# A change to a kernel

A Trainium2 kernel in raw Bass. Each change is traced through the code before it is run; then its result is given, and at the end why.

## The inputs

The reference program's inputs, by name, type and shape:

~~~text
x: float32 [4, 1024, 1024]
fside_BxSxS_0: float32 [4, 1024, 1024]
cond_512: float32 [4, 256]
L0_cond_w: float32 [1024]
L0_cond_u: float32 [1024]
L0_ffn_workspace: float32 [16, 1024]
L0_ffn_compete_w: float32 [16, 1024]
L0_ffn_compete_b: float32 [16]
L0_ffn_write_w: float32 [1024, 1024]
L0_ffn_write_b: float32 [1024]
L0_ffn_in_proj_w: float32 [3072, 1024]
L0_ffn_in_proj_b: float32 [3072]
L0_ffn_out_proj_w: float32 [1024, 1024]
L0_ffn_out_proj_b: float32 [1024]
L0_ffn_ig_w: float32 [1, 1024]
L0_ffn_ig_b: float32 [1]
L0_ffn_norm_pre_w: float32 [1024]
L0_ffn_norm_post_w: float32 [1024]
~~~

## The kernel

This version passes the check below. Parts that the changes do not touch are left out, as marked.

~~~python
import concourse.bass as bass
from concourse import mybir
from contextlib import ExitStack
fp32 = mybir.dt.float32
bf16 = mybir.dt.bfloat16
ALU = mybir.AluOpType
ACT = mybir.ActivationFunctionType
AXX = mybir.AxisListType.X
AXXY = mybir.AxisListType.XY
P = 128
B, T, C = 4, 1024, 1024
TD = 256
S, K = 16, 4
H = C // 64
NC = C // P
# ... lines 16 to 18 left out
HP = H // 2
Q = 4
TQ = T // Q
# ... lines 22 to 26 left out
def wait(eng, sem, count):
    if not (isinstance(count, int) and count <= 0):
        eng.wait_ge(sem, count)
# ... lines 30 to 40 left out
def build(nc, xT, kT, x, cond, w_cols, u_cols, work_t, cw_cols, npre_cols, npost_cols, cb_col, wr_T, wr_b, wq, wk_T,
          wv_T, bq_cols, bk_cols, bv_cols, wo_T, wo_b, npost, out):
    with ExitStack() as ctx:
        def sb(name, shape, dt=fp32):
            return ctx.enter_context(nc.sbuf_tensor(name, shape, dt))
        def sem(name):
            return ctx.enter_context(nc.semaphore(name))
# ... lines 48 to 50 left out
        xn_d = [nc.dram_tensor(f"x{t}_natural_scratch", [2 * B * T, C // 2], fp32).ap() for t in range(2)]
        rows_in = [sem(f"rows_in_{k}") for k in range(K)]
        xn_out = [[[sem(f"x{t}_natural_out_{pr}_{p}") for p in range(2)] for pr in range(2)] for t in range(2)]
        fold_ps, top_ok, idx_ok, sel_ok, e4_ok, w4_ok, xb_ok = (
            sem(v) for v in ("fold_ps", "top", "index", "sel", "e4", "w4", "Xb"))
# ... lines 56 to 78 left out
        def cut(at, n):
            return work[:, at:at + n]
# ... lines 81 to 88 left out
        weights = {"wr": (wr_T, [W0[:, 1024 * a:1024 * a + 1024] for a in range(8)]),
# ... lines 90 to 93 left out
        w_in = [[sem(f"weights_in_{i}_{a}") for a in range(8)] for i in range(3)]
        w_place = {"wr": 0, "wk": 1, "wv": 2, "wq": 0, "wo": 1}
        w_count = {"wr": (16, 48), "wk": (16, 48), "wv": (16, 32), "wq": (32, 64), "wo": (32, 64)}
        early = [(v, a) for v in ("wr", "wk", "wv") for a in range(8)]
        def send_weights(sp, v, a):
            sp.dma_start(weights[v][1][a], weights[v][0][:, a, :]).then_inc(w_in[w_place[v]][a], 16)
        def natural_stored(eng, t, m):
            if m >= 0:
                eng.wait_ge(xn_out[t][m // 16][m % 2], 16 * (m % 16 // 2 + 1))
        banks = [ctx.enter_context(nc.psum_tensor(f"bank{i}", [P, 2 * 512], fp32)) for i in range(4)]
# ... lines 104 to 107 left out
        cin = sem("const_in")
        c_id = sem("const_ident")
        c_dve = sem("const_dve")
        c_act = sem("const_act")
        hc_base, hc_dup, hc_in = (sem(f"head_const_{v}") for v in ("base", "dup", "in"))
# ... lines 113 to 123 left out
        def constants_sp(sp):
            sp.dma_start(kbuf[0], kT[0, :, :]).then_inc(k_in[0], 16)
            sp.dma_start(condb.rearrange("p (b d) -> p b d", b=B),
                         cond.rearrange("(o b) d -> o b d", o=1).broadcast_to([P, B, TD])).then_inc(cin, 16)
# ... lines 128 to 134 left out
        def constants_pool(pool):
# ... lines 136 to 141 left out
            for q in range(Q):
                nc.gpsimd.affine_select(out=fold[:], in_=fold[:], compare_op=ALU.not_equal, fill=1.0,
                                        base=-32 * q, pattern=[[0, 2], [-1, S]], channel_multiplier=1).then_inc(c_id, 1)
                pool.wait_ge(c_id, 5 + q)
        def constants_dve(dve):
# ... lines 147 to 157 left out
            step(nc.vector.tensor_reduce(small[:, 0:4], condb.rearrange("p (b d) -> p b d", b=B), AXX, ALU.add))
            step(nc.vector.tensor_tensor(cwz[:, :, 0:S], cwraw.rearrange("p (c s) -> p c s", c=NC),
                                         nprec[:].rearrange("p (c o) -> p c o", o=1).broadcast_to([P, NC, S]),
                                         ALU.mult))
            dve.wait_ge(c_act, 3)
            step(nc.vector.tensor_scalar(small[:, 8:12], small[:, 4:8], 1.0, None, ALU.add))
            step(nc.vector.reciprocal(small[:, 12:16], small[:, 8:12]))
            step(nc.vector.tensor_scalar(small[:, 16:20], small[:, 12:16], 0.5, 0.5, ALU.mult, ALU.add))
            step(nc.vector.tensor_scalar(small[:, 20:24], small[:, 12:16], 0.2, 0.8, ALU.mult, ALU.add))
            half = small[:, 16:20].rearrange("p (b o) -> p b o", o=1).broadcast_to([P, B, NC])
            g4 = small[:, 20:24].rearrange("p (b o) -> p b o", o=1).broadcast_to([P, B, NC])
            step(nc.vector.tensor_tensor(decay[:].rearrange("p (b c) -> p b c", b=B),
                                         wcol[:].rearrange("p (b c) -> p b c", b=B), half, ALU.mult))
            step(nc.vector.tensor_tensor(decay_ps.rearrange("p (b c) -> p b c", b=B),
                                         wcol[:].rearrange("p (b c) -> p b c", b=B), half, ALU.mult))
            step(nc.vector.tensor_tensor(decay2, decay[:], decay_ps, ALU.mult))
            step(nc.vector.tensor_copy(gain[:], g4))
        def head_constants_dve(dve):
            dve.wait_ge(c_id, 4)
            for q in range(B):
                nc.vector.memset(base[32 * q:32 * q + 32, 1:2], 2.0 * T * q + 0.25).then_inc(hc_base, 1)
            quarters = ident[:].rearrange("p (q r) -> p q r", q=Q)
            nc.vector.tensor_reduce(base[:, 0:1], quarters[:, :, S:32], AXXY, ALU.add).then_inc(hc_base, 1)
            dve.wait_ge(hc_base, B + 1)
            nc.vector.tensor_tensor(base[:, 0:1], base[:, 0:1], base[:, 1:2], ALU.add).then_inc(hc_dup, 1)
            for h in range(2):
                nc.vector.tensor_copy(dup[:, :, h, :], quarters[:, :, 0:S]).then_inc(hc_dup, 1)
            nc.vector.tensor_reduce(sumq[:, 0:32], ident[:].rearrange("p (q r) -> p r q", q=Q), AXX, ALU.add)\
                .then_inc(hc_base, 1)
            dve.wait_ge(hc_base, B + 2)
            nc.vector.tensor_copy(sumq[:, 32:P].rearrange("p (q r) -> p q r", q=Q - 1),
                                  sumq[:, 0:32].rearrange("p (o r) -> p o r", o=1).broadcast_to([P, Q - 1, 32]))\
                .then_inc(hc_dup, 1)
        def constants_act(act):
# ... lines 192 to 194 left out
            nc.scalar.activation(wcol[:], wcol[:], ACT.Exp, scale=-1.0).then_inc(c_act, 1)
# ... lines 196 to 198 left out
            nc.scalar.activation(small[:, 4:8], small[:, 0:4], ACT.Exp, scale=-1.0).then_inc(c_act, 1)
        HT = T // 2
        ev, od = slice(0, HT), slice(HT, T)
# ... lines 202 to 210 left out
        lgacc = cut1(17408, B * TQ).rearrange("p (b t) -> p b t", b=B)
        ps_num, ps_den, ps_nat = banks[0], banks[1], banks[2]
        ps_lg, ps_ss = banks[3][:, 0:TQ], banks[3][:, TQ:2 * TQ]
        head_sems, tail_sems = {}, {}
        def stage_sem(held, name):
            if name not in held:
                held[name] = sem(name)
            return held[name]
        def fold_logits(done):
            for q in range(Q):
                for b in (2, 3):
                    last = nc.tensor.matmul(fold_to[32 * b:32 * b + 32, q * TQ:(q + 1) * TQ], dup[:, q, :, :],
                                            lgacc[:, b, :], start=True, stop=True, skip_group_check=True)
            last.then_inc(done, 1)
        fold_to, lgfold = banks[3], cut(48640, T)
        def pair_rows(pr):
            return slice(64 * pr, 64 * pr + 64)
# ... lines 228 to 230 left out
        def top_index(dve, t, pr, logit):
# ... lines 232 to 235 left out
            for rows, to in ((slice(0, 64), slice(0, 64)),) if pr == 0 else \
                    ((slice(64, 96), slice(0, 32)), (slice(96, P), slice(32, 64))):
                nc.vector.tensor_scalar(gidx[pr][to, :], idx8[rows, 0:K], 2.0, base[rows, 0:1], ALU.mult, ALU.add)\
                    .then_inc(idx_ok, 1)
            nc.vector.tensor_scalar(top8[h, 8:12], top8[h, 0:4], cbcol[h, :], None, ALU.add).then_inc(sel_ok, 1)
# ... lines 241 to 263 left out
        def sum_rows(dve, t, pr, k):
# ... lines 265 to 270 left out
            else:
                dve.wait_ge(xb_ok, 2 * K * t + K * pr + k)
                nc.vector.scalar_tensor_tensor(Xb[h, :], rowsG[k][h, :], top8[h, 8 + k:9 + k], Xb[h, :],
                                               ALU.mult, ALU.add).then_inc(xb_ok, 1)
        x0_out = sem("x0_out")
# ... lines 276 to 279 left out
        sumk_ok, den_ok, guard_ok, l2_ok = csem("sumk_ok"), csem("den_ok"), csem("guard_ok"), csem("l2_ok")
        s_ok, y_ok, euv_used, num_ok = csem("s_ok"), csem("y_ok"), csem("euv_used"), csem("num_ok")
        x0_ok, sq_ok, nat_ok, nat_ev = csem("x0_ok"), csem("sq_ok"), csem("nat_ok"), csem("nat_ev")
        lg_ok, lg_ev = csem("lg_ok"), csem("lg_ev")
        rln_ok, rstd_ok, fold_in = csem("rln_ok"), csem("rstd_ok"), csem("fold_in")
        CH = C // 2
        XbT, t1, tsum, natk, natv, wsT = (
            [cut(24576 + at + 256 * pr, 256) for pr in range(2)] for at in (0, 512, 1024, 1536, 2304, 2816))
# ... lines 288 to 298 stand in the diff
        obias = lgT
        xTb = [cut(36864 + 1024 * p, 1024).rearrange("p (c t) -> p c t", c=NC) for p in range(2)]
        xT_in = [sem("xT_in_even"), sem("xT_in_odd")]
        xr = [cut(45184 + 1024 * p, C) for p in range(2)]
        xr_in = [sem("xr_in_even"), sem("xr_in_odd")]
        xn_tiles = [v.rearrange("(m p h) c -> m p (h c)", m=NT, h=2) for v in xn_d]
        def load_x(sp, t, b, tc, m, p):
            if t == 0:
# ... lines 307 to 314 left out
        def head(t):
            h = Parts()
            def hsem(name):
                return stage_sem(head_sems, f"head_{name}")
            c_in, st_s = hsem("constants_in"), hsem("bias_out")
            sc_ps = stage_sem(tail_sems, "tail_scores_ps")
            xbt_ps, xbt_ok, wr_ps, t1_ok, t2_ok = (hsem(x) for x in ("XbT_ps", "XbT", "write_ps", "t1", "t2"))
            ssq_ok, ln_ok, rs_ok, ws_ok, wst_ps = (hsem(x) for x in ("ssq", "ln", "rstd", "ws", "wsT_ps"))
# ... lines 323 to 329 stand in the diff
            psW = [banks[2 * pr][:, 512:768] for pr in range(2)]
            psV, psVT = psW, [banks[2 * pr][:, 768:1024] for pr in range(2)]
            psQ = [banks[2 * pr][:, 768:769] for pr in range(2)]
            psC = banks[1][:, 0:256]
            def wait_weights(eng, v, a):
                eng.wait_ge(w_in[w_place[v]][a], w_count[v][t])
            def prod(i):
                return banks[(0, 3)[i % 2]]
# ... lines 338 to 348 stand in the diff
                                 .rearrange("(o c) -> o c", o=1).broadcast_to([32, TQ])).then_inc(c_in, 16)
            def sp_program(sp):
                for a in range(8):
                    sp.wait_ge(wr_ps, 8 + a + 1)
                    send_weights(sp, "wq", a)
                for a in range(8):
                    sp.wait_ge(kk_ps, 8 + a + 1)
                    send_weights(sp, "wo", a)
                sp.wait_ge(ob_zero, 1)
                sp.dma_start(obias[0:S, :], wo_b.rearrange("(o c) -> o c", o=1).broadcast_to([S, C])).then_inc(ob_in, 16)
                sp.wait_ge(sb_ok, 1)
                for g in range(2):
                    sp.dma_start(sb_d[:, 4 * g:4 * g + 4, :].rearrange("b j s -> j b s"),
                                 brows[::32, P * g:P * g + P].rearrange("j (b s) -> j b s", b=B))\
                        .then_inc(st_s, 16)
                for pr in range(2):
                    for p in range(2):
                        sp.wait_ge(xn_out[t][pr][p], 16 * 8)
                sp.wait_ge(x0_out if t == 0 else x1T_out, 16 * NT)
                sp.wait_ge(st_s, 32)
                sp.dma_start(sbias.rearrange("p b x -> p (b x)"),
                             sb_d.rearrange("(o b) h r -> o (b h r)", o=1).broadcast_to([P, B * HS]))\
                    .then_inc(bias_in, 16)
# ... lines 372 to 377 stand in the diff
                    for q in range(Q):
                        last = nc.tensor.matmul(
                            ps[32 * q:32 * q + 32, :], xT[:, c, :], weights[name][1][c][:, TQ * q:TQ * q + TQ],
                            start=(c == 0), stop=(c == NC - 1), skip_group_check=True)
                    last.then_inc(done, 1)
            def unfold(ps, src, done):
                for j in range(2):
                    last = nc.tensor.transpose(ps[:, j * P:(j + 1) * P], src[:, j * P:(j + 1) * P], ident[:])
                last.then_inc(done, 1)
            def pe_columns(pe, pr):
                pe.wait_ge(xb_ok, 2 * K * t + K * pr + K)
                for j in range(4):
                    last = nc.tensor.transpose(psX[pr][:, j * P:(j + 1) * P], Xb[:, j * P:(j + 1) * P], ident[:])
                last.then_inc(xbt_ps, 1)
            def pe_write(pe, pr, at, to):
                if at == 0:
                    pe.wait_ge(xbt_ok, 2 * pr + 2)
                project(pe, psW[pr], XbT[pr], "wr", wr_ps, at, to)
            def pe_program(pe):
# ... lines 397 to 405 left out
                def values(pr, at, to):
                    if at == 0:
                        pe.wait_ge(ln_ok, pr + 1)
                    project(pe, psV[pr], wsT[pr], "wv", vv_ps, at, to)
# ... lines 410 to 431 left out
                for hp in range(HP):
                    r0 = 32 * (hp % 4)
                    last = nc.tensor.matmul(psC[r0:r0 + 1, hp // 4 * P:(hp // 4 + 1) * P], bqc[:, hp:hp + 1],
                                            kkz[:, hp, :, :], start=True, stop=True, skip_group_check=True)
                last.then_inc(sb_ps, 1)
                values_turned(1)
                pe.wait_ge(vv_ok, 4)
                for hp in range(HP):
                    ps = prod(hp)
                    wait_product(pe, hp - 2)
                    wait_weights(pe, "wq", hp)
                    for c in range(NC):
                        last = nc.tensor.matmul(ps[:, c * P:(c + 1) * P],
                                                weights["wq"][1][hp][:, c * P:(c + 1) * P], kkz[:, hp, :, :],
                                                start=True, stop=True)
# ... lines 447 to 469 stand in the diff
                                            start=(c == 0), stop=(c == NC - 1))
                last.then_inc(sc_ps, 1)
            def copy_product(eng, copy, i):
                eng.wait_ge(prod_ps, i + 1)
                copy(Amat[:, :, i, :].rearrange("p b (c r) -> p b c r", c=NC),
                     prod(i)[:, :].rearrange("p (c b r) -> p b c r", c=NC, b=B))\
                    .then_inc(ev_d if i % 2 else ev_a, 1)
            def pool_program(pool, used):
# ... lines 478 to 484 left out
                nc.gpsimd.memset(obias[:], 0.0).then_inc(ob_zero, 1)
            def act_columns(act, pr):
                act.wait_ge(xbt_ps, pr + 1)
                for half in range(2):
                    nc.scalar.activation(
                        XbT[pr][:, 4 * half:4 * half + 4, :].rearrange("p j (b s) -> p j b s", b=2),
                        psX[pr].rearrange("p (j b h s) -> p j b h s", j=4, b=B, h=2)[:, :, 2 * pr:2 * pr + 2, half, :],
                        ACT.Copy).then_inc(xbt_ok, 1)
            def act_program(act):
                def norm(pr):
# ... lines 495 to 498 left out
                    nc.scalar.activation(q[:, 1:2], psQ[pr], ACT.Ln, bias=tiny[:, 2:3], scale=1.0 / C)\
                        .then_inc(ln_ok, 1)
                    act.wait_ge(ln_ok, pr + 1)
                    nc.scalar.activation(q[:, 2:3], q[:, 1:2], ACT.Exp, scale=-0.5).then_inc(rs_ok, 1)
                def keys(pr):
                    act.wait_ge(kk_ps, NC * (pr + 1))
                    act.wait_ge(rs_ok, pr + 1)
                    nc.scalar.activation(natk[pr], psK[pr], ACT.Copy, scale=hstat[:, 4 * pr + 2:4 * pr + 3])\
                        .then_inc(kn_ok, 1)
                def values(pr):
                    act.wait_ge(vv_ps, NC * (pr + 1))
                    nc.scalar.activation(natv[pr], psV[pr], ACT.Copy, scale=hstat[:, 4 * pr + 2:4 * pr + 3])\
                        .then_inc(vn_ok, 1)
                top_exp(act, t, 1)
                norm(0)
# ... lines 514 to 522 stand in the diff
                values(0)
                keys(1)
# ... lines 525 to 534 stand in the diff
                dve.wait_ge(c_in, 16 * Q)
                if t == 0:
                    dve.wait_ge(hc_in, 16 * 9)
                for pr in range(2):
                    nc.vector.tensor_tensor(t1[pr], wbb, ws[:, 0 if t == 0 else pr, :], ALU.add).then_inc(t1_ok, 1)
                top_weights(dve, t, 1)
                def written(pr):
                    dve.wait_ge(wr_ps, NC * (pr + 1))
                    dve.wait_ge(t1_ok, pr + 1)
                    nc.vector.tensor_tensor(tsum[pr], psW[pr], t1[pr], ALU.add).then_inc(t2_ok, 1)
                    dve.wait_ge(wst_ps, pr + 1)
                    nc.vector.tensor_tensor(wsT[pr].rearrange("p (q j) x -> p j q x", q=Q),
                                            psN[pr].rearrange("p (j q x) -> p j q x", j=2, q=Q),
                                            npostc[:].rearrange("p (q j o) -> p j q o", q=Q, o=1)
                                            .broadcast_to([P, 2, Q, 32]), ALU.mult).then_inc(wsT_ok, 1)
                    dve.wait_ge(rs_ok, pr + 1)
                    if pr == 0:
                        dve.wait_ge(t1_ok, 2)
                    nc.vector.scalar_tensor_tensor(ws[:, pr, :], tsum[pr], hstat[:, 4 * pr + 2:4 * pr + 3], npq,
                                                   ALU.mult, ALU.mult).then_inc(ws_ok, 1)
                def spread(pr, ps, z, bias, have, done):
                    dve.wait_ge(have, pr + 1)
# ... lines 557 to 566 stand in the diff
                for k in range(K):
# ... lines 568 to 574 stand in the diff
                spread(1, psKT, kkz, bkc, kt_ps, kk_ok)
                dve.wait_ge(sb_ps, 1)
                nc.vector.tensor_copy(brows[:, 0:2 * P], psC).then_inc(sb_ok, 1)
                spread(1, psVT, vvz, bvc, vt_ps, vv_ok)
# ... lines 579 to 589 stand in the diff
            return h
        def stage1(nexth):
            with nc.Block() as block:
                @block.sync
                def _(sp):
                    def store_natural(n):
                        b, c = n // NC, n % NC
                        wait(sp, nat_ev, n + 1)
                        rows = xn_d[0].rearrange("(b u p h) c -> b h p u c", b=B, u=NC, h=2)
                        sp.dma_start(rows[b, c // 4, :, :, c % 4 * P:c % 4 * P + P],
                                     nst[n % 2].rearrange("p (u c) -> p u c", u=NC)).then_inc(xn_out[0][n // 16][n % 2], 16)
                    constants_sp(sp)
                    for n in range(NT):
# ... lines 603 to 607 left out
                        if n == 3:
                            sp.dma_start(npb, npost.rearrange("(o c) -> o c", o=1).broadcast_to([P, C])).then_inc(hc_in, 16)
                            for q in range(Q):
                                quarter, part = slice(TQ * q, TQ * q + TQ), slice(32 * q, 32 * q + 32)
# ... lines 612 to 614 left out
                        if 4 <= n < 28:
                            send_weights(sp, *early[n - 4])
                        if 20 <= n < 24:
                            q = n - 20
                            wait(sp, lg_ev, 2)
                            for b in range(2):
                                for e in range(2):
                                    to = 32 * b + S * e
                                    sp.dma_start(lgfold[to:to + S, TQ * q:TQ * q + TQ], lgacc[32 * q:32 * q + S, b, :])\
# ... lines 624 to 640 left out
                def _(act):
                    nc.scalar.preload_act_table_set("natural_log_exp_and_others")
                    constants_act(act)
                    for i in range(NT + 3):
                        if i < NT:
# ... lines 646 to 652 left out
                            nc.scalar.activation(r, r, ACT.Exp, scale=-1.0).then_inc(er_raw, 1)
                        if 0 <= i - 3 < NT:
# ... lines 655 to 657 left out
                            nc.scalar.activation(nst[n % 2], ps_nat[:, :], ACT.Copy).then_inc(nat_ev, 1)
                            if n % NC == NC - 1:
                                wait(act, lg_ok, n + 1)
                                wait(act, lg_ev, n // NC)
                                nc.scalar.activation(rstd, ps_ss, ACT.Ln, bias=tiny[:, 2:3], scale=1.0 / C)\
                                    .then_inc(rln_ok, 1)
                                wait(act, rln_ok, n // NC + 1)
                                nc.scalar.activation(rstd, rstd, ACT.Exp, scale=-0.5).then_inc(rstd_ok, 1)
                        if 0 <= i - 2 < NT:
                            n = i - 2
                            wait(act, s_ok, n + 1)
                            nc.scalar.activation(den[n % 2], den[n % 2], ACT.Exp, scale=-1.0).then_inc(y_ok, 1)
                            if n == NT - 1:
                                top_exp(act, 0, 0)
                        if i < NT:
# ... lines 673 to 679 left out
                            nc.scalar.activation(diag[i % 2], ident[:], ACT.Copy, scale=decay[:, i:i + 1])\
# ... lines 681 to 699 left out
                def _(dve):
                    constants_dve(dve)
                    def half(dst, src, d, done, x, y):
                        nc.vector.scalar_tensor_tensor(dst[:, x], src[:, y], d, src[:, x], ALU.mult, ALU.add)\
                            .then_inc(done, 1)
                    def forward(v, d2, done):
                        nc.vector.tensor_tensor_scan(v[:, od], d2, v[:, od], 0.0, ALU.mult, ALU.add).then_inc(done, 1)
                    def backward(v, d2, done):
                        back = v[:, ev][:, ::-1]
                        nc.vector.tensor_tensor_scan(back, d2, back, 0.0, ALU.mult, ALU.add).then_inc(done, 1)
# ... lines 710 to 717 left out
                    for n in range(NT + 1):
# ... lines 719 to 746 left out
                        if n > 0:
# ... lines 748 to 752 left out
                            scale = gain[:].rearrange("p b c -> p (b c)")[:, n - 1:n]
# ... lines 754 to 773 left out
                def _(pool):
# ... lines 775 to 792 left out
                    for i in range(1, NT + 2):
# ... lines 794 to 796 left out
                        if i > 1:
# ... lines 798 to 801 left out
                            nc.gpsimd.tensor_tensor(den[n % 2], den[n % 2], rbuf[n % 3], ALU.add).then_inc(s_ok, 1)
# ... lines 803 to 808 left out
                def _(pe):
                    pe.wait_ge(c_id, 8)
                    def add(ps, w, v, at, start):
                        n = v.shape[-1]
                        return nc.tensor.matmul(ps[:, at:at + n], w, v, start=start, stop=not start,
                                                skip_group_check=True)
                    for n in range(NT + 1):
                        p = n % 2
                        if n > 0:
                            g = gfv[1 - p]
                            wait(pe, gfv_ok, 2 * n)
                            add(ps_num, ident[:], g[:, ev], 0, False)
                            add(ps_num, ident[:], g[:, od], HT, False)
                            add(ps_num, diag[1 - p], g[:, HT:T - 1], 1, False)
                            add(ps_num, diag[1 - p], g[:, 1:HT], HT, False).then_inc(num_ok, 1)
                        if n < NT:
# ... lines 825 to 827 left out
                            add(ps_den, ident[:], gfk[:, ev], 0, True)
                            add(ps_den, ident[:], gfk[:, od], HT, True)
                            add(ps_den, diag[p], gfk[:, HT:T - 1], 1, False)
                            add(ps_den, diag[p], gfk[:, 1:HT], HT, False).then_inc(sumk_ok, 1)
                        if n > 0:
                            wait(pe, x0_ok, n)
                            wait(pe, nat_ev, n - 1)
                            for tc in range(NC):
                                last = nc.tensor.transpose(ps_nat[:, tc * P:(tc + 1) * P], x0T[:, tc * P:(tc + 1) * P],
                                                           ident[:])
                            last.then_inc(nat_ok, 1)
                        if n < NT:
                            wait(pe, euv_ok, n + 1)
                            wait(pe, x0_ok, n)
                            add(ps_num, ident[:], euv[p][:, ev], 0, True)
                            add(ps_num, ident[:], euv[p][:, od], HT, True).then_inc(euv_used, 1)
                        if n > 0:
# ... lines 845 to 848 left out
                            for ps, w, v in ((ps_lg, cwz[:, c, :], x0T), (ps_ss, sumsq_w[:], den[1 - p])):
                                for q in range(Q):
                                    last = nc.tensor.matmul(ps[32 * q:32 * q + 32, :], w, v[:, q * TQ:(q + 1) * TQ],
                                                            start=(c == 0 and ps is ps_lg), stop=(c == NC - 1),
                                                            skip_group_check=True)
                            last.then_inc(lg_ok, 1)
                    pe.wait_ge(lg_ev, B)
# ... lines 856 to 860 left out
        x1s = [cut(38912 + 1024 * i, 1024) for i in (0, 1)]
        y = cut(40960, C)
        sc = [cut(41984 + 256 * i, 256) for i in (0, 1)]
        att, attT = cut(42496, 256), cut(42752, 256)
        x1T, lp = cut(43008, C), cut(44032, P)
        lognat = [cut(44160 + P * i, P).rearrange("p (b h s) -> p b h s", b=B, h=2) for i in range(NC)]
        xo = [cut(43008, C), cut(44032, C)]
        junk = cut(47232, 512).bitcast(bf16)
        stat = sb("stat", [P, 8])
        mx, den16 = sb("mx", [P, H]), sb("den16", [P, H])
        def tail(t, nexth):
            first = t == 0
# ... lines 873 to 881 left out
            if first:
# ... lines 883 to 891 left out
            ps_s = [banks[0][:, 0:256], banks[0][:, 512:768]]
            ps_at, ps_l = banks[1][:, 0:256], banks[1][:, 512:640]
            ps_l2, ps_lt = banks[1][:, 640:672], banks[1][:, 768:768 + P]
            ps_o, ps_x = banks[2], banks[3]
            rcp, mxp = (den16[:], mx[:]) if first else (banks[3][:, 512:528], banks[3][:, 528:544])
# ... lines 897 to 902 left out
            def turned_to(m):
                return ps_lt if m < NT else (banks[1][:, 0:P], banks[2][:, 0:P], banks[2][:, 512:512 + P])[m - NT]
            def tiles(eng, body, lag):
                if first:
                    for n in range(NT + lag):
                        body(n, n % 2)
                else:
                    over_tiles(eng, body, lag)
            with nc.Block() as block:
                @block.sync
                def _(sp):
                    def store(m, p):
                        if first:
# ... lines 916 to 919 left out
                        elif isinstance(m, int) and m == NT - 2:
                            sp.wait_ge(last_fin, 1)
                            sp.dma_start(out[m, :, :], x1s[p]).then_inc(x1_out[p], 16)
                        elif isinstance(m, int) and m == NT - 1:
                            for h in range(2):
                                half = slice(CH * h, CH * h + CH)
# ... lines 926 to 930 left out
                    def load_residual(m, p):
                        if not (isinstance(m, int) and m < 2):
                            wait(sp, y_ok, m - 1)
                            load_rows(sp, t, m, p)
                        if not first:
                            wait(sp, fin, m - 1)
                            sp.dma_start(xo[p], x[m, :, :]).then_inc(xo_in[p], 16)
                    def step(b, tc, m, p):
                        if not (isinstance(m, int) and m < 2):
                            wait(sp, sc_ps, m - 1)
                            load_x(sp, t, b, tc, m, p)
                        if exists(m - 4):
# ... lines 943 to 949 stand in the diff
                            for tc in range(NC):
                                step(b, tc, b * NC + tc, tc % 2)
                        else:
                            with sp.Fori(0, NC // 2) as j:
                                for p in range(2):
                                    step(b, j * 2 + p, j * 2 + (b * NC + p), p)
                    if first:
                        wait(sp, sc_ps, NT)
# ... lines 958 to 972 left out
                def _(pe):
                    def scores(m, p, part):
# ... lines 975 to 978 left out
                        for c in range(4 * part, 4 * part + 4):
                            last = nc.tensor.matmul(ps_s[p], xTb[p][:, c, :], Amat[:, i, :, c * 32:c * 32 + 32],
                                                    start=(c == 0), stop=(c == NC - 1))
                        if part == 1:
                            last.then_inc(sc_ps, 1)
                    def body(m, p):
                        if exists(m + 1):
                            scores(m + 1, 1 - p, 0)
                        if exists(m):
                            wait(pe, att_ok, m + 1)
                            wait(pe, at_ev, m)
                            for k in range(2):
                                last = nc.tensor.transpose(ps_at[:, k * P:(k + 1) * P], att[:, k * P:(k + 1) * P],
                                                           ident[:])
                            last.then_inc(at_ps, 1)
                        if first and turns(m) and m < NT:
                            logits_turned(m)
                            if m == NT - 1:
                                nexth.pe_columns(pe, 0)
                        if exists(m + 1):
                            scores(m + 1, 1 - p, 1)
                        if exists(m):
# ... lines 1001 to 1006 stand in the diff
                                    for k in range(2):
                                        last = nc.tensor.matmul(ps_o[:, cols], attT[:, k * P:(k + 1) * P],
                                                                Bmat[k][:, i, cols], start=(k == 0), stop=(k == 1),
                                                                skip_group_check=True)
                                    last.then_inc(last_o, 1)
                            else:
                                for k in range(2):
                                    for h in range(2):
                                        cols = slice(512 * h, 512 * h + 512)
                                        last = nc.tensor.matmul(ps_o[:, cols], attT[:, k * P:(k + 1) * P],
                                                                Bmat[k][:, i, cols], start=(k == 0), stop=(k == 1),
                                                                skip_group_check=True)
                                last.then_inc(o_ps, 1)
                        if first and exists(m - 2):
                            logits_of(m - 2)
                        if first and exists(m - 1):
                            columns_of(m - 1, 1 - p)
                        if first and exists(m - 2):
# ... lines 1025 to 1031 left out
                    def logits_of(n):
# ... lines 1033 to 1035 left out
                        for c in range(NC):
                            q = c % Q
                            last = nc.tensor.matmul(ps_l[32 * q:32 * q + 32, :], cwz[:, c, :],
                                                    (x1T if n < NT - 1 else y)[:, c * P:(c + 1) * P],
                                                    start=(c < Q), stop=(c >= Q), skip_group_check=True)
                        last.then_inc(l_ps, 1)
                    def columns_of(n, p):
                        wait(pe, x1_ok, n + 1)
                        for c in range(NC):
                            last = nc.tensor.transpose(ps_x[:, c * P:(c + 1) * P], x1s[p][:, c * P:(c + 1) * P],
                                                       ident[:])
                        last.then_inc(xt_ps, 1)
# ... lines 1048 to 1051 left out
                    if first:
# ... lines 1053 to 1070 left out
                def _(dve):
                    def submax(m, p):
                        s3 = sc[p].rearrange("p (h s) -> p h s", h=H)
                        wait(dve, sc_ps, m + 1)
                        wait(dve, bias_in, 16 * (t + 1))
                        nc.vector.tensor_tensor(sc[p], ps_s[p], sbias[:, m // NC, :], ALU.add)\
# ... lines 1077 to 1080 left out
                        nc.vector.tensor_tensor(s3, s3,
                                                mxp.rearrange("p (h o) -> p h o", o=1).broadcast_to([P, H, S]),
                                                ALU.subtract).then_inc(sub_ok, 1)
                    def logits_natural(m, p):
                        if first and exists(m - 3):
# ... lines 1086 to 1092 left out
                    def residual(m, p):
                        if exists(m - 1):
# ... lines 1095 to 1098 left out
                            nc.vector.tensor_tensor(y, ps_o[:, :], xr[1 - p], ALU.add).then_inc(y_ok, 1)
                    def body(m, p):
                        if exists(m):
                            e3 = sc[p].rearrange("p (h s) -> p h s", h=H)
                            wait(dve, e_ok, m + 1)
                            nc.vector.tensor_reduce(den16[:], e3, AXX, ALU.add).then_inc(sum_ok, 1)
# ... lines 1105 to 1108 left out
                            nc.vector.tensor_tensor(att.rearrange("p (h s) -> p h s", h=H), e3,
                                                    rcp.rearrange("p (h o) -> p h o", o=1)
                                                    .broadcast_to([P, H, S]), ALU.mult).then_inc(att_ok, 1)
                        if first and m == NT:
# ... lines 1113 to 1118 left out
                        elif first and m == NT + 1:
                            wait(dve, xt_ps, NT)
                            nc.vector.tensor_copy(y[:, CH:C], ps_x[:, CH:C]).then_inc(xt_ev, 1)
# ... lines 1122 to 1129 left out
                        if exists(m - 1):
                            if not first and isinstance(m, int) and m == NT - 1:
# ... lines 1132 to 1137 left out
                                nc.vector.scalar_tensor_tensor(x1s[0], x1s[0], stat[:, 2:3], xo[0], ALU.mult, ALU.add)\
# ... lines 1139 to 1141 left out
                            if not first:
# ... lines 1143 to 1149 left out
                        if first and m == 25:
                            wait(dve, lt_ev, NC)
                            top_rows(dve, 1, 0, lgT)
                        if first and m == 26:
                            top_index(dve, 1, 0, lgT)
                        if first and m == 28:
                            top_weights(dve, 1, 0)
                        if first and m in (29, 30):
                            for k in (2 * m - 58, 2 * m - 57):
                                sum_rows(dve, 1, 0, k)
                    def last_rows(z):
                        wait(dve, xr_in[1], NT * 16)
                        for h in range(2):
                            half = slice(CH * h, CH * h + CH)
# ... lines 1164 to 1167 left out
                            nc.vector.tensor_tensor(y[:, half], ps_o[:, half], xr[1][:, half], ALU.add)\
# ... lines 1169 to 1177 left out
                        for h in range(2):
                            half = slice(CH * h, CH * h + CH)
                            nc.vector.scalar_tensor_tensor(z[:, half], z[:, half], stat[:, 2:3], xo[1][:, half],
                                                           ALU.mult, ALU.add).then_inc(last_fin, 1)
# ... lines 1182 to 1189 left out
                def _(act):
                    nc.scalar.preload_act_table_set("natural_log_exp_and_others")
                    def expo(m, p):
                        wait(act, sub_ok, m + 1)
                        nc.scalar.activation(sc[p], sc[p], ACT.Exp, scale=SCALE).then_inc(e_ok, 1)
                    def att_rows(m):
                        wait(act, at_ps, m + 1)
                        wait(act, o_ps, m)
                        nc.scalar.activation(attT, ps_at, ACT.Copy).then_inc(at_ev, 1)
# ... lines 1199 to 1204 left out
                    def norm(m):
# ... lines 1206 to 1208 left out
                        nc.scalar.activation(stat[:, 1:2], stat[:, 0:1], ACT.Ln, bias=tiny[:, 2:3],
                                             scale=1.0 / C).then_inc(ln_ok, 1)
                        wait(act, ln_ok, m + 1)
                        nc.scalar.activation(stat[:, 2:3], stat[:, 1:2], ACT.Exp, scale=-0.5).then_inc(rs_ok, 1)
                    def logit_parts(m):
                        wait(act, l_ps, m + 1)
                        nc.scalar.activation(lp, ps_l, ACT.Copy).then_inc(lp_ok, 1)
# ... lines 1216 to 1219 left out
                    def next_norm(m, p):
                        q = stat2[p]
                        wait(act, ssq2_ok, m + 1)
                        nc.scalar.activation(q[:, 1:2], q[:, 0:1], ACT.Ln, bias=tiny[:, 2:3],
                                             scale=1.0 / C).then_inc(ln2_ok, 1)
                        wait(act, ln2_ok, m + 1)
                        nc.scalar.activation(q[:, 2:3], q[:, 1:2], ACT.Exp, scale=-0.5).then_inc(rs2_ok, 1)
                    def columns(m):
                        wait(act, xt_ps, m + 1)
                        if m < NT - 1:
                            wait(act, l_ps, m)
                            wait(act, x1T_out, m * 16)
                            nc.scalar.activation(x1T, ps_x[:, :], ACT.Copy).then_inc(xt_ev, 1)
                        else:
                            nc.scalar.activation(y[:, 0:CH], ps_x[:, 0:CH], ACT.Copy).then_inc(xt_ev, 1)
# ... lines 1235 to 1268 left out
                    else:
                        for h in range(2):
# ... lines 1271 to 1274 left out
                            if h == 0:
                                act.wait_ge(last_sq, 1)
                                nc.scalar.activation(stat[:, 4:5], stat[:, 0:1], ACT.Identity, bias=tiny[:, 2:3],
                                                     scale=1.0 / C).then_inc(last_eps, 1)
                        act.wait_ge(last_sq, 2)
                        act.wait_ge(last_eps, 1)
                        nc.scalar.activation(stat[:, 3:4], stat[:, 1:2], ACT.Ln, bias=stat[:, 4:5],
                                             scale=1.0 / C).then_inc(ln_ok, 1)
                        wait(act, ln_ok, NT)
                        nc.scalar.activation(stat[:, 2:3], stat[:, 3:4], ACT.Exp, scale=-0.5).then_inc(rs_ok, 1)
                if first:
                    @block.gpsimd
                    def _(pool):
                        for s in head_sems.values():
                            pool.sem_clear(s)
                        nc.gpsimd.memset(cut(44160, NC * P), 0.0).then_inc(zero_ok, 1)
                        gather_rows(pool, 1, 0)
                        nexth.pool(pool, tail_sems.values())
                else:
                    @block.gpsimd
                    def _(pool):
                        def body(m, p):
# ... lines 1297 to 1300 left out
                            nc.gpsimd.tensor_tensor(x1s[p], x1s[p], xo[p], ALU.add).then_inc(fin, 1)
# ... lines 1302 to 1307 left out
def kernel(**inputs):
# ... lines 1309 to 1312 left out
    def cols(v, rep=1):
# ... lines 1314 to 1353 left out
~~~

## The check

Each version is built for the chip and then run in the instruction-level simulator with its race detector on. The run must end, and the outputs must be finite and agree with the reference within bounds. A version can fail by a data race, a semaphore race, a deadlock, NaN or inf, wrong values, a read of memory that it has not written, or a refusal by the build. The simulator fills memory that was never written with NaN and refuses most reads of bytes that still belong to an earlier tile. The race detector takes semaphore waits and drains, with what follows from them, as order. Queue order serves between TensorE's matmuls and transposes, except in the row-tile case below; on another engine it does not order a compute instruction's write after an earlier compute instruction's read, whatever the distance. It also counts as data races, when nothing orders them, two engines on one PSUM bank and 32-partition quadrant, reads included; two matmuls from different row tiles of one tiling mode into one bank and quadrant; and two Pool instructions in which different Q7 cores both read or both write the same 16 partitions, the cores being counted from each operand's start partition. A wait on an engine's compute instruction covers its earlier compute instructions. Most reads of SBUF or PSUM bytes last written under another tensor's name are refused, padding included.

## Change 1, to the kernel above

~~~diff
--- before.py
+++ after.py
@@ -288,11 +288,21 @@
         XbT, wsT = ([v.rearrange("p (c x) -> p c x", c=NC) for v in z] for z in (XbT, wsT))
         wbb = cut(24576 + 2048, 256)
         kkz = cut(40960, 1024).rearrange("p (h b s) -> p h b s", h=HP, b=B)
-        vvz = cut(44160, 1024).rearrange("p (h b s) -> p h b s", h=HP, b=B)
+        vvz = cut(44160, 512).rearrange("p (h r b s) -> p h r b s", h=HP, r=2, b=2)
         brows = cut(36864, CH)
         Amat = AM.rearrange("p (b h x) -> p b h x", b=B, h=HP)
         Bmat = [BM[:, 4096 * k:4096 * k + 4096].rearrange("p (b x) -> p b x", b=B) for k in range(2)]
-        groups = [(k, b) for b in range(B) for k in range(2)]
+        groups = [(k, r) for r in range(2) for k in range(2)]
+        Bodd = [cut(1024 * g, C) for g in range(4)]
+        brows_in = [[sem(f"B_rows_in_{r}_{e}") for e in range(2)] for r in range(2)]
+        def send_rows(sp, t, g, e):
+            k, r = groups[g]
+            sp.wait_ge(grp_odd[k], 2 * t + r + 1)
+            sp.wait_ge((grp_first if e else grp_second)[k], 2 * t + r + 1)
+            for j in range(4):
+                rows = slice(32 * j + S * e, 32 * j + S * e + S)
+                sp.dma_start(Bmat[k][rows, 2 * r + 1 - e, :], Bodd[g][rows, :]).then_inc(brows_in[r][e], 16)
+        grp_odd, grp_first, grp_second = ([sem(f"B_{v}_{k}") for k in range(2)] for v in ("odd", "first", "second"))
         sbias = sb("sbias", [P, B, HS])
         bias_in = sem("score_bias_in")
         x1T_out = sem("x1T_out")
@@ -323,7 +333,7 @@
             wsT_ok, kk_ps, kz, kk_ok, vv_ps, vv_ok = (hsem(x) for x in ("wsT", "kk_ps", "kkz0", "kk", "vv_ps", "vv"))
             ss_ps, kn_ok, vn_ok, kt_ps, vt_ps = (hsem(x) for x in ("ssq_ps", "kk_nat", "vv_nat", "kkT_ps", "vvT_ps"))
             prod_ps, ev_a, ev_d, sb_ps, sb_ok = (hsem(x) for x in ("prod_ps", "ev_act", "ev_dve", "sb_ps", "sb"))
-            grp_ps, grp_d, grp_a, ob_zero, ob_in = (hsem(x) for x in ("B_ps", "B_dve", "B_act", "bias_zero", "bias_in"))
+            grp_ps, ob_zero, ob_in = (hsem(x) for x in ("B_ps", "bias_zero", "bias_in"))
             psX = [banks[2 * pr][:, 0:512] for pr in range(2)]
             psN = [banks[2 * pr][:, 0:256] for pr in range(2)]
             psK, psKT = psN, [banks[2 * pr][:, 256:512] for pr in range(2)]
@@ -338,11 +348,8 @@
             def wait_product(eng, i):
                 if i >= 0:
                     eng.wait_ge(ev_d if i % 2 else ev_a, i // 2 + 1)
-            def group_bank(g):
-                return banks[1 + g % 3]
-            def wait_group(eng, g):
-                if g >= 0:
-                    eng.wait_ge(grp_a if g % 2 else grp_d, g // 2 + 1)
+            def group_bank(g, e):
+                return banks[(1, 2, 3, 0)[2 * (g % 2) + e]]
             def sp_write_bias(sp):
                 for q in range(Q):
                     sp.dma_start(wbb[32 * q:32 * q + 32, :], wr_b[TQ * q:TQ * q + TQ]
@@ -372,6 +379,8 @@
                 for m in range(2):
                     load_x(sp, t, 0, m, m, m)
                     load_rows(sp, t, m, m)
+                for g in range(2):
+                    send_rows(sp, t, g, 1)
             def project(pe, ps, xT, name, done, at, to):
                 for c in range(at, to):
                     wait_weights(pe, name, c)
@@ -447,23 +456,28 @@
                     last.then_inc(prod_ps, 1)
                 pe.wait_ge(vv_ok, 8)
                 pe.wait_ge(sb_ok, 1)
-                for g, (k, b) in enumerate(groups):
+                for g, (k, r) in enumerate(groups):
                     if g < 2:
                         for j in range(4):
                             wait_weights(pe, "wo", 4 * k + j)
-                    if g == 2:
+                    if g == 1:
+                        wait_product(pe, HP - 2)
                         wait_product(pe, HP - 1)
-                    wait_group(pe, g - 3)
+                    if g > 1:
+                        pe.wait_ge(grp_odd[k], 2 * t + r)
+                        pe.wait_ge(grp_first[k], 2 * t + r)
+                        pe.wait_ge(grp_second[k], 2 * t + r)
                     for half in range(2):
                         cols = slice(CH * half, CH * half + CH)
                         for j in range(4):
-                            last = nc.tensor.matmul(group_bank(g)[32 * j:32 * j + 32, cols],
-                                                    vvz[:, 4 * k + j, b, :], weights["wo"][1][4 * k + j][:, cols],
-                                                    start=True, stop=True, skip_group_check=True)
-                    last.then_inc(grp_ps, 1)
-                wait_product(pe, HP - 2)
-                wait_product(pe, HP - 1)
+                            for e in range(2):
+                                rows = slice(64 * e, 64 * e + 64)
+                                last = nc.tensor.matmul(group_bank(g, e)[32 * j:32 * j + 32, cols],
+                                                        vvz[rows, 4 * k + j, r, :, :], weights["wo"][1][4 * k + j][rows, cols],
+                                                        start=True, stop=True, skip_group_check=True)
+                        last.then_inc(grp_ps, 1)
                 pe.wait_ge(ob_zero, 1)
+                pe.wait_ge(grp_odd[1], 2 * t + 2)
                 pe.wait_ge(xT_in[0], 16 + 256 * t)
                 for c in range(NC):
                     last = nc.tensor.matmul(banks[0][:, 0:HS], xTb[0][:, c, :], Amat[:, 0, :, c * 32:c * 32 + 32],
@@ -514,9 +528,7 @@
                 zeros = ident[:].rearrange("p (o i) -> p o i", o=1).broadcast_to([P, HP, P])
                 if t == 1:
                     act.wait_ge(x1T_out, 16 * NT)
-                for z in (kkz, vvz):
-                    nc.scalar.activation(z.rearrange("p h b s -> p h (b s)"), zeros, ACT.Copy, scale=0.0)\
-                        .then_inc(kz, 1)
+                nc.scalar.activation(kkz.rearrange("p h b s -> p h (b s)"), zeros, ACT.Copy, scale=0.0).then_inc(kz, 1)
                 keys(0)
                 act_columns(act, 1)
                 norm(1)
@@ -525,10 +537,15 @@
                 values(1)
                 for i in range(0, HP, 2):
                     copy_product(act, lambda o, x: nc.scalar.activation(o, x, ACT.Copy), i)
-                for g in range(1, 8, 2):
-                    k, b = groups[g]
-                    act.wait_ge(grp_ps, g + 1)
-                    nc.scalar.activation(Bmat[k][:, b, :], group_bank(g)[:, :], ACT.Copy).then_inc(grp_a, 1)
+                for g, (k, r) in enumerate(groups):
+                    act.wait_ge(grp_ps, 2 * g + 2)
+                    if k == 0:
+                        act.wait_ge(grp_first[k], 2 * t + r + 1)
+                        nc.scalar.activation(Bmat[k][:, 2 * r + 1, :], group_bank(g, 0)[:, :], ACT.Copy).then_inc(grp_second[k], 1)
+                    else:
+                        nc.scalar.activation(Bodd[g], group_bank(g, 1)[:, :], ACT.Copy).then_inc(grp_odd[k], 1)
+                        act.wait_ge(grp_second[k], 2 * t + r + 1)
+                        nc.scalar.activation(Bmat[k][:, 2 * r, :], group_bank(g, 0)[:, :], ACT.Copy).then_inc(grp_first[k], 1)
             def dve_program(dve, logit):
                 top_rows(dve, t, 1, logit)
                 top_index(dve, t, 1, logit)
@@ -557,10 +574,16 @@
                     for j in range(2):
                         for e in range(2):
                             rows = slice(64 * e, 64 * e + 64)
+                            have_s = ps[pr][rows, P * j:P * j + P].rearrange("p (q b s) -> p q b s", q=Q, b=2)
+                            if z is kkz:
+                                to = z[rows].rearrange("p (q j) (r b) (e s) -> p j q r (b e) s", j=2, r=2, e=2)\
+                                    [:, j, :, pr, slice(0, 4, 3) if e == 0 else slice(1, 3), :]
+                            else:
+                                to = z[rows].rearrange("p (q j) r b s -> p j q r b s", j=2)[:, j, :, pr, :, :]
+                                if e == 1:
+                                    have_s = have_s[:, :, ::-1, :]
                             nc.vector.tensor_tensor(
-                                z[rows].rearrange("p (q j) b s -> p j q b s", j=2)
-                                [:, j, :, 2 * pr:2 * pr + 2, S * e:S * e + S],
-                                ps[pr][rows, P * j:P * j + P].rearrange("p (q b s) -> p q b s", q=Q, b=2),
+                                to, have_s,
                                 bias[rows, :].rearrange("p (q j o i) -> p j q o i", j=2, o=1, i=1)[:, j, :, :, :]
                                 .broadcast_to([64, Q, 2, S]), ALU.add).then_inc(done, 1)
                 written(0)
@@ -568,7 +591,7 @@
                     if k == 0:
                         dve.wait_ge(xbt_ps, 1)
                     sum_rows(dve, t, 1, k)
-                dve.wait_ge(kz, 2)
+                dve.wait_ge(kz, 1)
                 spread(0, psKT, kkz, bkc, kt_ps, kk_ok)
                 written(1)
                 spread(0, psVT, vvz, bvc, vt_ps, vv_ok)
@@ -579,11 +602,13 @@
                 for i in range(1, HP, 2):
                     copy_product(dve, nc.vector.tensor_copy, i)
                 dve.wait_ge(ob_in, 16)
-                for g in range(0, 8, 2):
-                    k, b = groups[g]
-                    dve.wait_ge(grp_ps, g + 1)
-                    nc.vector.tensor_tensor(Bmat[k][:, b, :], group_bank(g)[:, :], obias[:], ALU.add)\
-                        .then_inc(grp_d, 1)
+                for g, (k, r) in enumerate(groups):
+                    dve.wait_ge(grp_ps, 2 * g + 2)
+                    if k == 0:
+                        nc.vector.tensor_tensor(Bmat[k][:, 2 * r, :], group_bank(g, 0)[:, :], obias[:], ALU.add).then_inc(grp_first[k], 1)
+                        nc.vector.tensor_tensor(Bodd[g], group_bank(g, 1)[:, :], obias[:], ALU.add).then_inc(grp_odd[k], 1)
+                    else:
+                        nc.vector.tensor_copy(Bmat[k][:, 2 * r + 1, :], group_bank(g, 0)[:, :]).then_inc(grp_second[k], 1)
             h.sp_write_bias, h.sp = sp_write_bias, sp_program
             h.pe_columns, h.pe_write, h.pe = pe_columns, pe_write, pe_program
             h.act_columns, h.act, h.dve, h.pool = act_columns, act_program, dve_program, pool_program
@@ -943,7 +968,16 @@
                             store(m - 4, p)
                         if exists(m - 2):
                             load_residual(m - 2, p)
-                        if first and 4 <= m < 28:
+                        if isinstance(m, int) and m < 3:
+                            for k in range(2):
+                                send_rows(sp, t, (0, 2, 2)[m] + k, (0, 1, 0)[m])
+                        if first and m == 8:
+                            for r in range(2):
+                                for e in range(2):
+                                    sp.wait_ge(brows_in[r][e], 8 * 16)
+                        if first and 8 <= m < 28:
+                            send_weights(sp, *early[m - 8])
+                        if first and 24 <= m < 28:
                             send_weights(sp, *early[m - 4])
                     for b in range(B):
                         if b == 0 or first:
@@ -1001,6 +1035,12 @@
                             i = m // NC
                             wait(pe, at_ev, m + 1)
                             wait(pe, y_ok, m)
+                            if isinstance(m, int) and m == 0:
+                                pe.wait_ge(brows_in[0][1], 128 * t + 128)
+                            if isinstance(m, int) and m == 3:
+                                pe.wait_ge(brows_in[0][0], 128 * t + 128)
+                                for e in range(2):
+                                    pe.wait_ge(brows_in[1][e], 128 * t + 128)
                             if not first and isinstance(m, int) and m == NT - 1:
                                 for h in range(2):
                                     cols = slice(512 * h, 512 * h + 512)
~~~

### Trace

1. Hunks in order.
- Definitions: `vvz` shrinks to 512 columns at 44160 with layout (h r b s). `groups` becomes (k, r). New names are `Bodd` at work columns 0–4095, `send_rows`, four `brows_in` and six `grp_*` semaphores.
- `grp_d` and `grp_a` go. `group_bank(g, e)` picks banks 1, 2, 3, 0.
- SP head: `send_rows` for g 0 and 1, e=1.
- PE: 64-row matmuls per e, with new waits.
- ACT: `vvz` is no longer zeroed; new group copies.
- DVE: `spread` layouts, `kz` count 1, new group copies.
- SP tail: remaining rows, early weights delayed to m=8. PE tail: waits on `brows_in` at m=0 and m=3.

2. `kkz` layout. `"p (q j) (r b) (e s) -> p j q r (b e) s"` gives four slots per r. With e=0, `slice(0, 4, 3)` picks slots 0 and 3; with e=1, `slice(1, 3)` picks 1 and 2. Even b keeps head order; odd b swaps the two heads of a pair. Both sides of the add are [64, 4, 2, 16]. Slots not named keep the ACT zeros, and `dve.wait_ge(kz, 1)` matches the single remaining increment.

3. Does the swap reach every consumer? Scores use `Amat`, built from `kkz`. The bias comes from `psC`, also built from `kkz`. Softmax is per 16-column head. So for odd b, `att` columns carry (head 1, head 0) in each pair, and `Bmat` rows must follow.

4. `vvz` and the groups. The e=0 rows store b in order, the e=1 rows store `[:, :, ::-1, :]`. Bank (g, 0) therefore has rows 0–15 of each 32 = even b, head 0, and 16–31 = odd b, head 0. Bank (g, 1) has 0–15 = odd b, head 1, and 16–31 = even b, head 1. `Bmat[k][:, 2r]` and `[2r+1]` both take bank (g, 0) whole. `send_rows` with e=1 puts rows 16–31 of `Bodd` into b=2r; e=0 puts rows 0–15 into b=2r+1. That is the required order.

5. Output bias. `obias` is nonzero in rows 0–15 only. For k=0 even b it is added in `grp_first`; for odd b rows 0–15 come from `Bodd[g]`, which for k=0 also has `obias`. The ACT copy of odd b has none, but its rows 0–15 are replaced. Each softmax sums to one, so the bias enters once. For k=1 nothing is added, as before.

6. Is any `vvz` byte read unwritten, now that zeroing is gone? The writes cover j 2 × q 4 × r 2 × b 2 × s 16 = 512 columns on both row halves. `vv_ok` reaches 8 before the groups. The removed ACT write also carried `x1T_out` at t=1; that wait stays ahead of `kkz`, and DVE's first `vvz` write waits on `vt_ps`, which follows ACT's `vn_ok`. Later `xo[1]` covers these bytes; its load at m=3 follows `wait(sp, sc_ps, m - 1)`, after the groups on PE.

7. Row tiles. K=64 at partitions 0 or 64, M=32 at 32j, N=512: start partitions are 0/32/64/96 as the Trainium skill requires. The skill says different row tiles may not write one bank and quadrant together. Tile 0 writes pairs 1 and 3; tile 1 writes pairs 2 and 0. No physical bank sees both.

8. PSUM entry. g=0 needs pair 1 (`sb_ok`) and pair 2 (`vv_ok` 8). g=1 needs pairs 3 and 0, last used by products 7 and 6; both `wait_product` calls stand at g=1. For g=2, t=0: `grp_odd[0]`, `grp_first[0]` and `grp_second[0]` at least 1 cover all three readers of pairs 1 and 2. g=3 does the same with k=1. The first scores in pair 0 wait `grp_odd[1]` at 2t+2, the ACT read of that pair in g=3.

9. Reads against reads. The skill counts ACT and DVE reading one bank × quadrant as a collision. For k=0 ACT waits `grp_first` before pair 1, while DVE goes on to pair 2. For k=1 DVE reads pair 3 while ACT reads pair 0; ACT waits `grp_second` before pair 3. The consumers wait `2 * g + 2`, both halves.

10. Cycle check: ACT g=0 needs DVE g=0; ACT g=1 needs DVE g=1; PE g=2 needs only g=0; DVE never waits on ACT there. SP in the head waits `grp_odd` and `grp_first` after loading `obias` and the first x tiles, so nothing upstream needs it. No loop remains.

11. Semaphore counts. Each `grp_*` has one producing engine and two increments per t, and is made with `sem`, so outside the `head_sems` clear. The PE bounds 2t+1 and 2t+2 hold at t=1. Each `brows_in[r][e]` gets 2×4×16 = 128 per t and is waited only at full totals, so partial completions of DMAs sharing it do not mislead. The total of semaphores cannot be formed; eight net are added.

12. Row arrival. r=0, e=1 is waited at m=0; the rest at m=3, before b=1 at m=8. SP issues them at m=0, 1, 2; m=2 needs `sc_ps` 1, given in the head. For t=1 the m=3 wait needs m to be a Python int in `over_tiles`, whose lines are left out.

13. `Bodd` bytes. Where W0, `AM` and `BM` lie is left out. If columns 0–4095 are W0's first half, they hold wq, whose products precede `grp_ps` on PE. In t=0 the next overwrite is wr at m=8, after all four `brows_in` waits. Early sends: m 8–27 give items 0–19, m 24–27 also give 20–23, so 24 in all. Each goes out no sooner than before, so older readers stay covered.

14. Weighing. Printed counts, banks and permutation agree. The riskiest new accesses are the row DMAs into `Bmat` and reuse of `Bodd`, closed by the m=0 and m=3 PE waits and SP's m=8 wait. Residual risk lies in the hidden `over_tiles` peeling and W0 placement. The forecast is a pass.

Verdict before the run: it passes the check (chance of passing: 77 in 100).

### Result

The version passed the check.

## Why change 1 passed

A near version failed with a semaphore race:

~~~text
SemaphoreRace: SP (I-450) waits for semaphore $190 B_odd >= 1, which can be met by DVE (I-2322) (incremented it to 1) and also by Activation (I-1264) (incremented it to 2): on hardware the wait may pass after either.
~~~

From that version to this one (the hunks that bear on the fault; 2 others are left out):

~~~diff
--- before.py
+++ after.py
@@ -298,10 +298,10 @@
         def send_rows(sp, t, g, e):
             k, r = groups[g]
-            sp.wait_ge(grp_odd, 4 * t + g + 1)
-            sp.wait_ge(grp_first if e else grp_second, 4 * t + g + 1)
+            sp.wait_ge(grp_odd[k], 2 * t + r + 1)
+            sp.wait_ge((grp_first if e else grp_second)[k], 2 * t + r + 1)
             for j in range(4):
                 rows = slice(32 * j + S * e, 32 * j + S * e + S)
                 sp.dma_start(Bmat[k][rows, 2 * r + 1 - e, :], Bodd[g][rows, :]).then_inc(brows_in[r][e], 16)
-        grp_odd, grp_first, grp_second = (sem(f"B_{v}") for v in ("odd", "first", "second"))
+        grp_odd, grp_first, grp_second = ([sem(f"B_{v}_{k}") for k in range(2)] for v in ("odd", "first", "second"))
         sbias = sb("sbias", [P, B, HS])
         bias_in = sem("score_bias_in")
@@ -541,10 +541,10 @@
                     act.wait_ge(grp_ps, 2 * g + 2)
                     if k == 0:
-                        act.wait_ge(grp_first, 4 * t + g + 1)
-                        nc.scalar.activation(Bmat[k][:, 2 * r + 1, :], group_bank(g, 0)[:, :], ACT.Copy).then_inc(grp_second, 1)
+                        act.wait_ge(grp_first[k], 2 * t + r + 1)
+                        nc.scalar.activation(Bmat[k][:, 2 * r + 1, :], group_bank(g, 0)[:, :], ACT.Copy).then_inc(grp_second[k], 1)
                     else:
-                        nc.scalar.activation(Bodd[g], group_bank(g, 1)[:, :], ACT.Copy).then_inc(grp_odd, 1)
-                        act.wait_ge(grp_second, 4 * t + g + 1)
-                        nc.scalar.activation(Bmat[k][:, 2 * r, :], group_bank(g, 0)[:, :], ACT.Copy).then_inc(grp_first, 1)
+                        nc.scalar.activation(Bodd[g], group_bank(g, 1)[:, :], ACT.Copy).then_inc(grp_odd[k], 1)
+                        act.wait_ge(grp_second[k], 2 * t + r + 1)
+                        nc.scalar.activation(Bmat[k][:, 2 * r, :], group_bank(g, 0)[:, :], ACT.Copy).then_inc(grp_first[k], 1)
             def dve_program(dve, logit):
                 top_rows(dve, t, 1, logit)
@@ -606,8 +606,8 @@
                     dve.wait_ge(grp_ps, 2 * g + 2)
                     if k == 0:
-                        nc.vector.tensor_tensor(Bmat[k][:, 2 * r, :], group_bank(g, 0)[:, :], obias[:], ALU.add).then_inc(grp_first, 1)
-                        nc.vector.tensor_tensor(Bodd[g], group_bank(g, 1)[:, :], obias[:], ALU.add).then_inc(grp_odd, 1)
+                        nc.vector.tensor_tensor(Bmat[k][:, 2 * r, :], group_bank(g, 0)[:, :], obias[:], ALU.add).then_inc(grp_first[k], 1)
+                        nc.vector.tensor_tensor(Bodd[g], group_bank(g, 1)[:, :], obias[:], ALU.add).then_inc(grp_odd[k], 1)
                     else:
-                        nc.vector.tensor_copy(Bmat[k][:, 2 * r + 1, :], group_bank(g, 0)[:, :]).then_inc(grp_second, 1)
+                        nc.vector.tensor_copy(Bmat[k][:, 2 * r + 1, :], group_bank(g, 0)[:, :]).then_inc(grp_second[k], 1)
             h.sp_write_bias, h.sp = sp_write_bias, sp_program
             h.pe_columns, h.pe_write, h.pe = pe_columns, pe_write, pe_program
~~~

The likeliest break was the order among the group copies. `Bodd[g]` is written by DVE when k is 0 and by Activation when k is 1, and SP must not send its rows before the right copy has finished. The line that keeps this is `([sem(f"B_{v}_{k}") for k in range(2)] for v in ("odd", "first", "second"))`. Each semaphore then has one producing engine: DVE raises `grp_odd[0]`, `grp_first[0]` and `grp_second[1]`; Activation raises the other three. SP waits for `2 * t + r + 1` on the one belonging to its k.

The near version had one `grp_odd` for both k. SP's `sp.wait_ge(grp_odd, 4 * t + g + 1)` is 1 at t=0, g=0. The message names SP (I-450) waiting for that 1, which DVE (I-2322) or Activation (I-1264) could supply. Activation's `Bodd[1]` copy waits on `grp_ps` and earlier on `grp_first`, neither of which covers DVE's later `Bodd[0]` add. So the count could reach 1 with `Bodd[0]` unfinished, and SP would send stale rows (not run on a chip).

The deciding rule, that a wait must not be satisfiable by different unordered increments, comes from the message.

The trace in hindsight. The forecast was right. Step 11 decided it, with "one producing engine and two increments per t"; recounted against the DVE and Activation copies, that holds for all six semaphores, though the step does not list the producers. The recounts agree: 128 per `brows_in` per t, 24 early sends, eight net semaphores, `vv_ok` 8. The claim in step 6 that `vt_ps` follows `vn_ok`, the `over_tiles` part of step 12 and the W0 placement in step 13 rest on left-out lines. The result settles, under the simulator's check, the doubts about `over_tiles` peeling and W0 placement that step 14 kept open. Step 14 ranked the row DMAs as riskiest, while the near failure lay in the semaphores that guard those DMAs.

To carry over. When a copy loop is changed so that different engines take alternate groups, list for each semaphore which engine makes each increment, and check that no wait can be reached by another engine's increment before the intended one.
